# A change to a kernel

A Trainium2 kernel in raw Bass. Each change is traced through the code before it is run; then its result is given, and at the end why.

## The inputs

From the reference program:

~~~python
kernel_name = 'mk_gnn_ffn_d1_gnn_r8_44c12b'
~~~

The reference program's inputs, by name, type and shape:

~~~text
x: float32 [6250, 256]
src: int32 [106250]
dst: int32 [106250]
edge_type_400: int32 [106250]
L0_gnn_rel1: float32 [400, 256]
L0_gnn_W_in1: float32 [256, 256]
L0_gnn_W_out1: float32 [256, 256]
L0_gnn_W_loop1: float32 [256, 256]
L0_gnn_b1: float32 [256]
L0_gnn_rel2: float32 [400, 256]
L0_gnn_W_in2: float32 [256, 256]
L0_gnn_W_out2: float32 [256, 256]
L0_gnn_W_loop2: float32 [256, 256]
L0_gnn_b2: float32 [256]
L0_gnn_res: float32 [1]
L0_gnn_mu_w: float32 [256, 256]
L0_gnn_mu_b: float32 [256]
L0_ffn_Wr: float32 [256, 8]
L0_ffn_br: float32 [8]
L0_ffn_W1: float32 [8, 256, 512]
L0_ffn_b1: float32 [8, 512]
L0_ffn_W2: float32 [8, 512, 256]
L0_ffn_b2: float32 [8, 256]
L0_ffn_gamma: float32 [256]
L0_ffn_beta: float32 [256]
~~~

## The kernel

This version passes the check below. Parts that the changes do not touch are left out, as marked.

~~~python
from contextlib import ExitStack
import concourse.bass as bass
from concourse import mybir
ALU = mybir.AluOpType
# ... lines 5 to 10 stand in the diff
ds = bass.ds
P = 128
NODES, DIM = 6250, 256
DC = DIM // P
CHUNK = 2 * P
CHUNKS = -(-NODES // CHUNK)
NODES_PAD = CHUNKS * CHUNK
EDGES = 106250
HALF = EDGES // 2
GROUP = 4
RING = 16
GROUPS_IN_RING = RING // GROUP
TILES_HALF = -(-HALF // (P * RING)) * RING
TILES = 2 * TILES_HALF
GROUPS = TILES // GROUP
STEPS = TILES // RING
WIN = 64
HOT_ACT = 2
WINDOWS = -(-NODES // WIN)
ACC_W = NODES_PAD
assert NODES - 1 + WIN <= ACC_W
FAR = 16384
RELS = 400
TYPE_ROWS = GROUPS // 2
assert TYPE_ROWS <= P
# ... lines 36 to 42 stand in the diff
TOP = 2
EPS = 1e-5
DEEP = 4
BUFS = 4
CAPACITY = float(-(-NODES * 5 // (4 * EXPERTS)))
def wait_past(eng, sem, value):
    if not isinstance(value, int) or value > 0:
        eng.wait_ge(sem, value)
# ... lines 51 to 54 left out
def over_chunks(eng, *stages, ring=2, deep=None):
# ... lines 56 to 63 left out
    last = max(lag for lag, _ in stages)
# ... lines 65 to 72 left out
class Scope:
# ... lines 74 to 80 left out
    def sb(self, name, shape, dt=F32):
        return self.ctx.enter_context(self.nc.sbuf_tensor(f"{self.name}_{name}", shape, dt))
    def ps(self, name, shape, dt=F32):
        return self.ctx.enter_context(self.nc.psum_tensor(f"{self.name}_{name}", shape, dt))
    def sem(self, name):
        self.sems.append(self.nc.alloc_semaphore(f"{self.name}_{name}"))
        return self.sems[-1]
def rows_of(dram, c):
    return dram[ds(c * CHUNK, CHUNK), :].rearrange("(j p) d -> p j d", p=P)
def product(pe, out, a, b, first=True, last=True):
# ... lines 91 to 102 stand in the diff
        gmin = group_max[:, 0]
        gmax = group_max[:, 1]
        half_at = s.sb("half_at", [P, GROUPS])
        acc_at = s.sb("acc_at", [P, GROUPS])
        span = s.sb("span", [P, GROUPS])
# ... lines 108 to 110 left out
        e_t = s.sb("e_t", [P, BUFS, DC, CHUNK])
        stats = s.sb("stats", [P, BUFS, 2, 6])
        mv = s.sb("mv", [P, BUFS, 2, 2])
        rstd = s.sb("rstd", [P, BUFS, 2])
# ... lines 115 to 120 stand in the diff
        zeroed = s.sem("zeroed")
        chain = s.sem("chain")
        reduced = s.sem("reduced")
        x_in = [s.sem(f"x_in{b}") for b in range(BUFS)]
# ... lines 125 to 132 left out
        block = ctx.enter_context(nc.Block())
        @block.sync
        def _(sp):
            sp.dma_start(dst_i[:], dst_tiles).then_inc(dst_in, 16)
            sp.dma_start(types_i[0:TYPE_ROWS], types.rearrange("(p k) -> p k", p=TYPE_ROWS)).then_inc(types_in, 16)
            sp.dma_start(K["res"][:], res.partition_broadcast(P)).then_inc(res_in, 16)
            sp.dma_start(K["src"][:], src_tiles).then_inc(src_in, 16)
            def load(c, b, n):
                wait_past(sp, emb_done, c + 1 - BUFS)
                sp.dma_start(x_rows[:, b], rows_of(x, c)).then_inc(x_in[b], 16)
            def store(c, b, n):
                sp.wait_ge(emb_done, c + 1)
                sp.dma_start(rows_of(emb, c), e_rows[:, b]).then_inc(stored[b], 16)
                sp.wait_ge(copied, c + 1)
                sp.dma_start(emb_t[ds(c, 1)].rearrange("o p f -> p (o f)"),
                             e_t[:, b].rearrange("p k n -> p (k n)")).then_inc(stored[b], 16)
# ... lines 149 to 154 stand in the diff
        def _(pool):
            pool.memset(K["ident"][:], 0.0).then_inc(consts, 1)
            pool.memset(K["ones_r"][:].bitcast(F32), 1.0).then_inc(consts, 1)
# ... lines 158 to 170 stand in the diff
            pool.partition_all_reduce(group_max[:].rearrange("p h g -> p (h g)"),
                                      row_max[:].rearrange("p h g -> p (h g)"), P,
                                      bass.bass_isa.ReduceOp.max).then_inc(reduced, 1)
            def inverse_deviation(c, b, n):
                pool.wait_ge(mv_done, 2 * c + 2)
                wait_past(pool, emb_done, c + 1 - BUFS)
                pool.tensor_tensor(rstd[:, b], mv[:, b, :, 1], K["eps"][:], ALU.add).then_inc(rstd_done, 1)
                pool.wait_ge(rstd_done, 2 * c + 1)
                pool.tensor_tensor(rstd[:, b], rstd[:, b], K["minus_half"][:, 0:2], ALU.pow).then_inc(rstd_done, 1)
            over_chunks(pool, (0, inverse_deviation), ring=BUFS)
        @block.vector
        def _(dve):
            dve.wait_ge(dst_in, 16)
# ... lines 184 to 189 stand in the diff
                                     ALU.is_lt, ALU.mult).then_inc(chain, 1)
            dve.wait_ge(chain, 4)
            for h, v in enumerate((neg, real)):
                dve.tensor_reduce(row_max[:, h], v[:].rearrange("p (g t) -> p g t", t=GROUP), AX_X,
                                  ALU.max).then_inc(chain, 1)
# ... lines 195 to 202 left out
            def normalize(c, b, n):
# ... lines 204 to 206 left out
                for j in range(2):
                    ins = dve.tensor_scalar(e_rows[:, b, j], x_rows[:, b, j], mv[:, b, j, 0:1],
                                            rstd[:, b, j:j + 1], ALU.subtract, ALU.mult)
# ... lines 210 to 216 stand in the diff
                              gmin.unsqueeze(2).to_broadcast([P, GROUPS, GROUP]), ALU.add).then_inc(chain, 1)
            dve.tensor_tensor(acc_at[:], half_at[:], gmin, ALU.subtract).then_inc(chain, 1)
            dve.tensor_copy(K["half_at"][:], half_at[:]).then_inc(chain, 1)
            dve.wait_ge(chain, 10)
            dve.tensor_copy(K["acc_at"][:], acc_at[:]).then_inc(chain, 1)
# ... lines 222 to 235 stand in the diff
                for k in range(DC):
                    for j in range(2):
                        ins = pe.transpose(tr[b][:, k, j * P:(j + 1) * P],
                                           e_rows[:, b, j, k * P:(k + 1) * P], K["ident"][:])
                ins.then_inc(tr_done, 1)
            over_chunks(pe, (0, transpose), ring=BUFS)
        @block.scalar
        def _(act):
            def copy(c, b, n):
                act.wait_ge(tr_done, c + 1)
                wait_past(act, stored[b], 32 * n)
                act.copy(e_t[:, b], tr[b][:]).then_inc(copied, 1)
            def clear(c, b, n):
# ... lines 249 to 255 stand in the diff
        for lag, stage in stages:
            step = i + (q - lag) // GROUPS_IN_RING
            g = GROUPS_IN_RING * i + q - lag
            if not isinstance(g, int) or 0 <= g < GROUPS:
                stage(g, (q - lag) % GROUPS_IN_RING, step)
    apart = 2 if rolled else STEPS
    for i in range(apart):
        for q in range(GROUPS_IN_RING):
            turn(i, q)
    if rolled:
        with eng.Fori(apart, STEPS) as i:
            for q in range(GROUPS_IN_RING):
# ... lines 268 to 281 stand in the diff
        m_lo = s.sb("m_lo", [P, 2, GROUP, DIM], F32R)
        sel = s.sb("sel", [P, GROUPS_IN_RING, (GROUP + 1) * WIN], F32R)
        sums_sb = s.sb("sums_sb", [WIN, 2, DIM + 2])
        shifted = s.sb("shifted", [P, GROUP])
        win_base = s.sb("win_base", [P, 1])
        rg = [s.ps(f"rg{b}", [P, GROUP, DIM]) for b in range(2)]
        typ = [s.ps(f"typ{b}", [P, GROUP * P]) for b in range(2)]
# ... lines 289 to 297 stand in the diff
        hot_done = s.sem("hot_done")
        distances = s.sem("distances")
        hot_act = s.sem("hot_act")
# ... lines 301 to 312 left out
        win_selected = s.sem("win_selected")
        win_summed = s.sem("win_summed")
        win_added = s.sem("win_added")
# ... lines 316 to 326 stand in the diff
                    pool.indirect_dma_start(xg[:, GROUP * q + t, :], None, nodes,
                                            bass.IndirectOffsetOnAxis(ap=at, axis=0)).then_inc(gathered[q], 16)
            over_groups(pool, (0, gather))
        @block.scalar
# ... lines 331 to 338 stand in the diff
                wait_past(act, summed, g - 1)
                act.copy(m_hi[:, q % 2, :, 0:DIM], rg[q % 2][:]).then_inc(hi_done, 1)
            def distance(g, q, i):
                act.wait_ge(typ_done, g + 1)
                wait_past(act, rel_done, g - 1)
                for c in range(HOT_ACT):
                    act.activation(hot[:, q % 2, c], typ[q % 2][:], ACT.Abs,
                                   bias=K["minus_type"][:, c:c + 1]).then_inc(distances, 1)
            def one_hot(g, q, i):
                for c in range(HOT_ACT):
                    act.wait_ge(distances, HOT_ACT * g + c + 1)
                    ins = act.activation(hot[:, q % 2, c], hot[:, q % 2, c].bitcast(F32), ACT.Relu,
                                         bias=1.0, scale=-1.0)
                ins.then_inc(hot_act, 1)
# ... lines 353 to 357 left out
            with act.If(widest < WIN):
                over_groups(act, (0, distance), (2, high), (0, one_hot), (4, copy_sums))
            with act.Else():
# ... lines 361 to 384 stand in the diff
                dve.wait_ge(rel_done, g + 1)
                dve.tensor_tensor(rg[q % 2][:], xg[:, at, :], rg[q % 2][:], ALU.mult).then_inc(messages, 1)
            def low(g, q, i):
                dve.wait_ge(hi_done, g + 1)
                wait_past(dve, summed, g - 1)
                dve.tensor_tensor(m_lo[:, q % 2], rg[q % 2][:], m_hi[:, q % 2, :, 0:DIM].bitcast(F32),
                                  ALU.subtract).then_inc(lo_done, 1)
            def select(out, dst):
                return dve.tensor_tensor(out, K["node_iota"][:].unsqueeze(1).to_broadcast([P, GROUP, WIN]),
                                         dst.unsqueeze(2).to_broadcast([P, GROUP, WIN]), ALU.is_equal)
            def add(b, base, acc_at, added, counted):
                part = K["acc"][:, ds(acc_at, WIN), :]
                dve.tensor_tensor(part, part, sums_t[b][:, 0:DC, :].rearrange("p k n -> p n k"),
                                  ALU.add).then_inc(added, 1)
                if first:
                    part = K["deg"][:, ds(base, WIN)]
                    dve.tensor_tensor(part, part, sums_t[b][:, DC, :], ALU.add).then_inc(counted, 1)
            def short():
                def one_window(g, q, i):
                    wait_past(dve, summed, g + 1 - GROUPS_IN_RING)
                    select(sel[:, q, 0:GROUP * WIN].rearrange("p (t n) -> p t n", n=WIN),
                           K["dst_rel"][:, ds(GROUP * g, GROUP)]).then_inc(selected, 1)
                def add_window(g, q, i):
                    half_at = 0 if g < GROUPS // 2 else ACC_W
# ... lines 409 to 415 left out
            def long():
# ... lines 417 to 419 left out
                def pick_row(g, q, i):
                    if q % 2 == 0:
                        wait_past(dve, typ_done, g)
                        wait_past(dve, picked, 2 * i + q // 2)
                        dve.tensor_copy(pick[0:TYPE_ROWS], K["ident"][0:TYPE_ROWS, ds(2 * i + q // 2, 1)]
                                        .to_broadcast([TYPE_ROWS, P])).then_inc(picked, 1)
                def all_windows(g, q, i):
                    half_at = dve.value_load(K["half_at"][0:1, ds(g, 1)], min_val=0, max_val=ACC_W)
                    dve.memset(win_base[:], -float(WIN)).then_inc(win_step, 1)
                    with dve.Fori(0, WINDOWS) as w:
                        dve.wait_ge(win_step, g * (2 * WINDOWS + 1) + 2 * w + 1)
                        dve.tensor_scalar(win_base[:], win_base[:], float(WIN), None, ALU.add).then_inc(win_step, 1)
                        dve.wait_ge(win_step, g * (2 * WINDOWS + 1) + 2 * w + 2)
                        dve.tensor_scalar(shifted[:], K["dst"][:, ds(GROUP * g, GROUP)], win_base[:, 0:1], None,
                                          ALU.subtract).then_inc(win_step, 1)
                        dve.wait_ge(win_step, g * (2 * WINDOWS + 1) + 2 * w + 3)
                        select(sel[:, q, 0:GROUP * WIN].rearrange("p (t n) -> p t n", n=WIN), shifted[:]).then_inc(win_selected, 1)
                        dve.wait_ge(win_summed, g * WINDOWS + w + 1)
                        add(0, w * WIN, half_at + w * WIN, win_added, win_deg)
                over_groups(dve, (0, pick_row), (2, message), (0, one_hot), (2, low), (3, all_windows), rolled=True)
                dve.wait_ge(win_added, GROUPS * WINDOWS + 1)
            widest = dve.value_load(K["span"][0:1, 0:1], min_val=0, max_val=2 * FAR)
            with dve.If(widest < WIN):
                short()
            with dve.Else():
# ... lines 445 to 451 stand in the diff
                wait_past(pe, hot_act, g - 1)
                if isinstance(g, int):
                    row = K["ident_r"][0:TYPE_ROWS, g // 2:g // 2 + 1].to_broadcast([TYPE_ROWS, P])
                else:
                    pe.wait_ge(picked, 2 * i + q // 2 + 1)
                    row = pick[0:TYPE_ROWS, :]
                pe.matmul(typ[q % 2][:], row, K["typ"][0:TYPE_ROWS, q % 2 * GROUP * P:(q % 2 + 1) * GROUP * P],
                          start=True, stop=True).then_inc(typ_done, 1)
            def relation_rows(g, q, i):
# ... lines 461 to 471 stand in the diff
                    pe.wait_ge(selected, g + 1)
                    pe.wait_ge(lo_done, g + 1)
                    wait_past(pe, acc_added, g - 1)
                    if first:
                        wait_past(pe, deg_added, g - 1)
                    for t in range(GROUP):
                        lhs = sel[:, q, t * WIN:t * WIN + P]
                        pe.matmul(sums[q % 2][:], lhs, m_hi[:, q % 2, t, :], start=(t == 0), stop=False)
                        ins = pe.matmul(sums[q % 2][:, 0:DIM], lhs, m_lo[:, q % 2, t, :], start=False,
                                        stop=(t == GROUP - 1))
                    ins.then_inc(summed, 1)
                def turn_over(g, q, i):
                    pe.wait_ge(sums_copied, g + 1)
                    for k in range(DC):
                        ins = pe.transpose(sums_t[q % 2][:, k, :], sums_sb[:, q % 2, k * P:(k + 1) * P],
                                           K["ident"][0:WIN, 0:WIN])
                    if first:
                        ins = pe.transpose(sums_t[q % 2][:, DC, :],
                                           sums_sb[:, q % 2, DIM:DIM + 1].to_broadcast([WIN, P]),
                                           K["ident"][0:WIN, 0:WIN])
                    ins.then_inc(turned, 1)
                over_groups(pe, (0, spread_types), (1, relation_rows), (3, one_window), (4, turn_over))
            def long():
                def sum_window(q):
                    for k in range(DC):
                        for part in (m_hi, m_lo):
                            for t in range(GROUP):
                                ins = pe.matmul(sums_t[0][:, k, :], part[:, q % 2, t, k * P:(k + 1) * P],
                                                sel[:, q, t * WIN:(t + 1) * WIN], start=(part is m_hi and t == 0),
                                                stop=(part is m_lo and t == GROUP - 1))
                    if first:
                        for t in range(GROUP):
                            ins = pe.matmul(sums_t[0][:, DC, :], K["ones_r"][:], sel[:, q, t * WIN:(t + 1) * WIN],
# ... lines 505 to 522 left out
def phase_dense(nc, K, layer, prev_t, next_t, next_rows, W_in, W_out, W_loop, b, tail=None):
    first = layer == 0
    with ExitStack() as ctx:
# ... lines 526 to 530 left out
        rows = work[:, 1].rearrange("p b (j d) -> p b j d", j=2)
# ... lines 532 to 589 left out
        def part(k, c):
# ... lines 591 to 593 left out
        block = ctx.enter_context(nc.Block())
        def low_part(eng, h, c, b):
            eng.wait_ge(scaled_hi, 2 * c + h + 1)
            wait_past(eng, lin_done, c - 1)
            eng.tensor_tensor(scaled[1][:, b, h], sums(h, c).rearrange("p n k -> p k n"),
                              scaled[0][:, b, h].bitcast(F32), ALU.subtract).then_inc(scaled_lo[h], 1)
        @block.sync
        def _(sp):
# ... lines 602 to 611 left out
            def load(c, b, n, d, m):
                wait_past(sp, h_done, c + 1 - DEEP)
                sp.dma_start(prev[:, d].rearrange("p k n -> p (k n)"),
                             prev_t[ds(c, 1)].rearrange("o p f -> p (o f)")).then_inc(prev_in[d], 16)
# ... lines 616 to 623 left out
            def store_rows(c, b, n, d, m):
                sp.wait_ge(rows_done, c + 1)
                sp.dma_start(rows_of(next_rows, c), rows[:, b]).then_inc(rows_out[b], 16)
            def store_x2(c, b, n, d, m):
# ... lines 628 to 630 left out
                sp.dma_start(rows_of(xl_dram, c), rows[:, b]).then_inc(rows_out[b], 16)
# ... lines 632 to 642 left out
        def _(pool):
            def previous_low(c, b, n, d, m):
                pool.wait_ge(prev_hi, c + 1)
                wait_past(pool, lin_done, c - 1)
                pool.tensor_tensor(prev_parts[1][:, b], prev[:, d], prev_parts[0][:, b].bitcast(F32),
                                   ALU.subtract).then_inc(prev_lo, 1)
# ... lines 649 to 676 left out
        def _(dve):
# ... lines 678 to 693 left out
                dve.scalar_tensor_tensor(h_t[:, b], h_t[:, b], K["res"][:, 0:1], prev[:, d], ALU.mult,
                                         ALU.add).then_inc(h_done, 1)
# ... lines 696 to 705 left out
            def normalize(c, b, n, d, m):
# ... lines 707 to 709 left out
                for j in range(2):
                    ins = dve.tensor_scalar(rows[:, b, j], x2[:, b, j], mv[:, b, j, 0:1], rstd[:, b, j:j + 1],
# ... lines 712 to 725 left out
        def _(pe):
            pe.wait_ge(w_split, 2)
            def linear(c, b, n, d, m):
# ... lines 729 to 732 left out
                for o in range(DC):
# ... lines 734 to 737 left out
                    for h in range(2):
                        for k in range(DC):
                            ins = product(pe, lin[b][:, o, :], [v[:, h, k, cols] for v in w],
                                          [v[:, b, h, k] for v in scaled], False, h == 1 and k == DC - 1)
                ins.then_inc(lin_done, 1)
            def to_rows(c, b, n, d, m):
                pe.wait_ge(h_done, c + 1)
                wait_past(pe, rows_done, c - 1)
                for j in range(2):
                    for k in range(DC):
                        ins = pe.transpose(tr[b][:, j, k * P:(k + 1) * P], h_t[:, b, k, j * P:(j + 1) * P],
                                           K["ident"][:])
                ins.then_inc(tr_done, 1)
            def project(c, b, n, d, m):
                pe.wait_ge(h_lo, c + 1)
                wait_past(pe, x2_done, c - 1)
                for j in range(2):
                    for k in range(DC):
                        ins = product(pe, mu[b][:, j, :], [v[:, k, j * P:(j + 1) * P] for v in h_parts],
                                      [v[:, 3, k, :] for v in w], k == 0, k == DC - 1)
                ins.then_inc(mu_done, 1)
            def to_columns(c, b, n, d, m):
                pe.wait_ge(rows_done, c + 1)
                wait_past(pe, cols_hi, c - 1)
                for k in range(DC):
                    for j in range(2):
                        ins = pe.transpose(tr[b][:, k, j * P:(j + 1) * P], rows[:, b, j, k * P:(k + 1) * P],
# ... lines 765 to 771 left out
        def _(act):
# ... lines 773 to 826 left out
def phase_ffn(nc, K, x2_dram, xl_dram, W1, b1, W2, b2, gamma, beta, out):
    with ExitStack() as ctx:
        s = Scope(nc, ctx, "ffn")
        U = TOP * HC
        area = K["in_deg"][:]
        used = 0
        def carve(*shape, part):
# ... lines 834 to 837 left out
            at = part[:, used:used + size]
# ... lines 839 to 863 left out
        one = s.sb("one", [P, 8])
# ... lines 865 to 903 left out
        block = ctx.enter_context(nc.Block())
        @block.sync
        def _(sp):
            sp.dma_start(affine[:, 0], gamma.partition_broadcast(P)).then_inc(small_in, 16)
            sp.dma_start(affine[:, 1], beta.partition_broadcast(P)).then_inc(small_in, 16)
            sp.wait_ge(top_ready, 1)
            chosen = [sp.value_load(top_i[0:1, k:k + 1], min_val=0, max_val=EXPERTS - 1) for k in range(TOP)]
            for k, e in enumerate(chosen):
                sp.dma_start(w1_raw[:, k], W1[ds(e, 1)].rearrange("o (c p) f -> p (o c) f", p=P)).then_inc(w1_in[k], 16)
                sp.dma_start(b1_sb[:, k], b1[ds(e, 1)].rearrange("o (c p) -> p (o c)", p=P),
                             allow_slow_non_contiguous=True).then_inc(b1_in, 16)
            for k, e in enumerate(chosen):
                sp.dma_start(w2_raw[:, k], W2[ds(e, 1)].rearrange("o (c p) d -> p (o c) d", p=P)).then_inc(experts_in, 16)
                sp.dma_start(b2_sb[:, k], b2[ds(e, 1)].rearrange("o d -> (o d)").partition_broadcast(P)).then_inc(experts_in, 16)
            def load(c, b, n):
                wait_past(sp, o_done, c - 1)
                sp.dma_start(xl[:, b], rows_of(xl_dram, c)).then_inc(rows_in[b], 16)
                sp.dma_start(x2[:, b], rows_of(x2_dram, c)).then_inc(rows_in[b], 16)
            def store(c, b, n):
                sp.wait_ge(o_done, c + 1)
                sp.dma_start(rows_of(out, c), o[:, b]).then_inc(stored[b], 16)
            over_chunks(sp, (0, load), (2, store))
            for k in range(2):
                sp.wait_ge(stored[k], 16 * ((CHUNKS + 1 - k) // 2))
        @block.gpsimd
        def _(pool):
            pool.wait_ge(small_in, 32)
            pool.wait_ge(weighted, 4)
            def add_bias(c, b, n):
                pool.wait_ge(rows_in[b], 32 * (n + 1))
                pool.tensor_tensor(xl[:, b], xl[:, b], affine[:, 2].unsqueeze(1).to_broadcast([P, 2, DIM]),
                                   ALU.add).then_inc(biased, 1)
                pool.tensor_tensor(x2[:, b], x2[:, b], affine[:, 1].unsqueeze(1).to_broadcast([P, 2, DIM]),
                                   ALU.add).then_inc(biased, 1)
            def inverse_deviation(c, b, n):
                pool.wait_ge(mv_done, 2 * c + 2)
                wait_past(pool, z_done, 2 * c - 2)
                pool.tensor_tensor(rstd[:, b], mv[:, b, :, 1], K["eps"][:], ALU.add).then_inc(rstd_done, 1)
                pool.wait_ge(rstd_done, 2 * c + 1)
                pool.tensor_tensor(rstd[:, b], rstd[:, b], K["minus_half"][:, 0:2], ALU.pow).then_inc(rstd_done, 1)
            over_chunks(pool, (0, add_bias), (0, inverse_deviation))
        @block.vector
        def _(dve):
            links = 0
            def link(ins):
                nonlocal links
                links += 1
                ins.then_inc(routed, 1)
# ... lines 952 to 954 left out
            dve.tensor_copy(mean_b, mean[:].unsqueeze(2).to_broadcast([P, DC, P])).then_inc(mean_ready, 1)
            dve.wait_ge(logits_done, 1)
            link(dve.tensor_tensor(lg[:], route[:, 0:EXPERTS], K["br"][:], ALU.add))
            def softmax(turn):
                link(dve.tensor_reduce(one[:, 0:1], lg[:], AX_X, ALU.max))
                dve.tensor_scalar(lg[:], lg[:], one[:, 0:1], None, ALU.subtract).then_inc(shifted, 1)
# ... lines 961 to 972 left out
            dve.tensor_tensor(lg[:, 0:1], top[:, 1:2], top[:, 0:1], ALU.subtract).then_inc(shifted, 1)
# ... lines 974 to 977 left out
            for k in range(TOP):
                dve.wait_ge(w1_hi, k + 1)
                dve.tensor_tensor(w1[1][:, k], w1_raw[:, k], w1[0][:, k].bitcast(F32), ALU.subtract).then_inc(w1_lo, 1)
            dve.wait_ge(experts_in, 64)
            for k in range(TOP):
                dve.tensor_scalar(w2_raw[:, k], w2_raw[:, k], w_top[:, k:k + 1], None, ALU.mult).then_inc(weighted, 1)
            dve.tensor_scalar(affine[:, 2], b2_sb[:, 0], w_top[:, 0:1], None, ALU.mult).then_inc(weighted, 1)
            dve.wait_ge(weighted, 3)
            dve.scalar_tensor_tensor(affine[:, 2], b2_sb[:, 1], w_top[:, 1:2], affine[:, 2], ALU.mult,
                                     ALU.add).then_inc(weighted, 1)
            def w2_low(c, *place):
                if isinstance(c, int) and c == 0:
                    dve.wait_ge(w2_split, 1)
                    dve.tensor_tensor(w2[1], w2_raw, w2[0].bitcast(F32), ALU.subtract).then_inc(w2_split, 1)
            def low(half):
                def stage(c, b, n):
                    dve.wait_ge(hid_hi, 2 * c + half + 1)
                    at = slice(half * U // 2, (half + 1) * U // 2)
                    dve.tensor_tensor(hid[1][:, b, at], full[:, half], hid[0][:, b, at].bitcast(F32),
                                      ALU.subtract).then_inc(hid_lo, 1)
                return stage
            def moments(c, b, n):
                dve.wait_ge(down_done, c + 1)
                dve.wait_ge(biased, 2 * c + 2)
                dve.tensor_tensor(y[:, b], down[b][:], xl[:, b], ALU.add).then_inc(y_done, 1)
# ... lines 1003 to 1008 left out
            def finish(c, b, n):
                dve.wait_ge(rstd_done, 2 * c + 2)
                for j in range(2):
                    dve.tensor_scalar(y[:, b, j], y[:, b, j], mv[:, b, j, 0:1], rstd[:, b, j:j + 1],
                                      ALU.subtract, ALU.mult).then_inc(z_done, 1)
                dve.wait_ge(z_done, 2 * c + 2)
                dve.tensor_tensor(y[:, b], y[:, b], affine[:, 0].unsqueeze(1).to_broadcast([P, 2, DIM]),
                                  ALU.mult).then_inc(g_done, 1)
                dve.wait_ge(g_done, c + 1)
                wait_past(dve, stored[b], 16 * n)
                dve.tensor_tensor(o[:, b], y[:, b], x2[:, b], ALU.add).then_inc(o_done, 1)
            over_chunks(dve, (2, moments), (0, low(0)), (2, finish), (0, low(1)), (0, w2_low))
        @block.tensor
        def _(pe):
            pe.wait_ge(mean_ready, 1)
            for k in range(DC):
                ins = pe.matmul(route[:, 0:EXPERTS], mean_b[:, k], K["wr"][:, k], start=(k == 0), stop=(k == DC - 1))
            ins.then_inc(logits_done, 1)
            def widen(c, b, n):
                for u in range(U):
                    if isinstance(c, int) and c == 0 and u % HC == 0:
                        pe.wait_ge(w1_lo, u // HC + 1)
                    wait_past(pe, gelu_done, U * c + u - 3)
                    for k in range(DC):
                        ins = product(pe, up[u % 4][:, 0:CHUNK],
                                      [w[:, u // HC, k, (u % HC) * P:(u % HC + 1) * P] for w in w1],
                                      [K["ln_parts"][:, part, ds(c, 1), k].rearrange("p o n -> p (o n)") for part in range(2)],
                                      k == 0, k == DC - 1)
                    ins.then_inc(up_done, 1)
            def narrow(c, b, n):
                pe.wait_ge(hid_lo, 2 * c + 2)
                wait_past(pe, y_done, c - 1)
                if isinstance(c, int) and c == 0:
                    pe.wait_ge(w2_split, 2)
                for j in range(2):
                    for u in range(U):
                        ins = product(pe, down[b][:, j, :], [h[:, b, u, j * P:(j + 1) * P] for h in hid],
                                      [w[:, u // HC, u % HC] for w in w2],
                                      u == 0, u == U - 1)
                ins.then_inc(down_done, 1)
            over_chunks(pe, (0, widen), (1, narrow))
        @block.scalar
        def _(act):
            for turn in range(2):
                act.wait_ge(shifted, turn + 1)
                act.activation(ex[:], lg[:], ACT.Exp).then_inc(exp_done, 1)
            act.wait_ge(shifted, 3)
            act.activation(ex[:, 0:1], lg[:, 0:1], ACT.Exp).then_inc(exp_done, 1)
            for k in range(TOP):
                act.wait_ge(w1_in[k], 16)
                act.copy(w1[0][:, k], w1_raw[:, k]).then_inc(w1_hi, 1)
            act.wait_ge(b1_in, 16 * TOP)
            def w2_high(c, *place):
                if isinstance(c, int) and c == 0:
                    act.wait_ge(weighted, 2)
                    act.copy(w2[0], w2_raw).then_inc(w2_split, 1)
            def gelu(half):
                def stage(c, b, n):
                    wait_past(act, hid_lo, 2 * c + half - 1)
                    for v in range(U // 2):
                        u = half * U // 2 + v
                        act.wait_ge(up_done, U * c + u + 1)
                        act.activation(full[:, half, v], up[u % 4][:, 0:CHUNK], ACT.Gelu,
                                       bias=b1_sb[:, u // HC, u % HC:u % HC + 1]).then_inc(gelu_done, 1)
                return stage
            def high(half):
                def stage(c, b, n):
                    act.wait_ge(gelu_done, U * c + (half + 1) * U // 2)
                    wait_past(act, down_done, c - 1)
                    act.copy(hid[0][:, b, half * U // 2:(half + 1) * U // 2], full[:, half]).then_inc(hid_hi, 1)
                return stage
            over_chunks(act, (0, gelu(0)), (0, high(0)), (0, gelu(1)), (0, high(1)), (0, w2_high))
def build(nc, a, out):
    emb = nc.dram_tensor("emb", [NODES_PAD, DIM], F32, kind="Internal").ap()
# ... lines 1083 to 1088 stand in the diff
        K = {}
        def keep(name, shape, dt=F32):
            K[name] = ctx.enter_context(nc.sbuf_tensor(name, shape, dt))
        for name, shape, alias, alias_shape in (("acc", [P, 2 * ACC_W, DC], "ln_parts", [P, 2, CHUNKS, DC, CHUNK]),
                                                ("deg", [P, ACC_W], "in_deg", [P, ACC_W])):
            at = -(-nc.sbuf_base // 32) * 32
            keep(name, shape)
            K[alias] = nc.alloc_sbuf_tensor_at(alias, alias_shape, F32R, offset=at)
            assert nc.sbuf_base == at + 4 * shape[1] * (shape[2] if len(shape) == 3 else 1)
        keep("ident", [P, P])
        keep("ones_r", [P, P], F32R)
# ... lines 1100 to 1105 stand in the diff
        keep("node_iota", [P, WIN])
        keep("res", [P, 1])
        keep("node_sums", [P, DC, CHUNKS])
        with ExitStack() as edge_tables:
            for name, shape, dt in (("dst", [P, TILES], F32), ("dst_rel", [P, TILES], F32),
                                    ("acc_at", [P, GROUPS], I32),
# ... lines 1112 to 1122 stand in the diff
                    a["L0_gnn_b2"], (a["x"], a["L0_gnn_mu_w"], a["L0_gnn_mu_b"], x2, xl, a["L0_ffn_Wr"],
                                          a["L0_ffn_br"]))
        phase_ffn(nc, K, x2, xl, *(a["L0_ffn_" + n] for n in ("W1", "b1", "W2", "b2", "gamma", "beta")),
                  out)
def kernel(**inputs):
# ... lines 1128 to 1138 left out
    arrays["src"] = np.ascontiguousarray(by_tiles(arrays["src"], 0).T)
    arrays["edge_type_400"] = by_tiles(arrays["edge_type_400"], 0).reshape(-1)
    arrays["dst"] = np.ascontiguousarray(by_tiles(arrays["dst"], FAR).T)
# ... lines 1142 to 1150 left out
~~~

## The check

Each version is built for the chip and then run in the instruction-level simulator with its race detector on. The run must end, and the outputs must be finite and agree with the reference within bounds. A version can fail by a data race, a semaphore race, a deadlock, NaN or inf, wrong values, a read of memory that it has not written, or a refusal by the build. The simulator fills memory that was never written with NaN and refuses most reads of bytes that still belong to an earlier tile.

## Change 1, to the kernel above

~~~diff
--- before.py
+++ after.py
@@ -5,6 +5,7 @@
 ACT = mybir.ActivationFunctionType
 F32 = mybir.dt.float32
 I32 = mybir.dt.int32
+I16 = mybir.dt.int16
 U32 = mybir.dt.uint32
 F32R = mybir.dt.float32r
 AX_X = mybir.AxisListType.X
@@ -36,7 +37,8 @@
 FULL = RELS // P
 REST = RELS - FULL * P
 RCHUNKS = FULL + 1
-assert 0 < REST and 2 * REST <= P
+STRIP = P // GROUP
+assert 0 < 2 * REST == STRIP
 HID = 512
 HC = HID // P
 EXPERTS = 8
@@ -91,12 +93,14 @@
     pe.matmul(out, a[1], b[0], start=first, stop=False)
     pe.matmul(out, a[0], b[1], start=False, stop=False)
     return pe.matmul(out, a[0], b[0], start=False, stop=last)
-def phase_setup(nc, K, x, dst_tiles, src_tiles, res, emb, emb_t, types):
+def phase_setup(nc, K, x, dst_tiles, src_tiles, res, emb, emb_t, types, types_16):
     with ExitStack() as ctx:
         s = Scope(nc, ctx, "set")
         dst_i = s.sb("dst_i", [P, TILES], I32)
         neg = s.sb("neg", [P, TILES])
         types_i = s.sb("types_i", [P, 2 * GROUP * P], I32)
+        types_h = s.sb("types_h", [P, 2 * GROUP * P], I16)
+        rows = s.sb("rows", [P, 3], I32)
         real = s.sb("real", [P, TILES])
         row_max = s.sb("row_max", [P, 2, GROUPS])
         group_max = s.sb("group_max", [P, 2, GROUPS])
@@ -115,6 +119,8 @@
         tr = [s.ps(f"tr{b}", [P, DC, CHUNK]) for b in range(BUFS)]
         dst_in = s.sem("dst_in")
         types_in = s.sem("types_in")
+        types_cast = s.sem("types_cast")
+        types_out = s.sem("types_out")
         res_in = s.sem("res_in")
         src_in = s.sem("src_in")
         consts = s.sem("consts")
@@ -149,6 +155,7 @@
             over_chunks(sp, (0, load), (3, store), ring=BUFS)
             sp.wait_ge(res_in, 16)
             sp.wait_ge(src_in, 16)
+            sp.wait_ge(types_out, 16 * GROUP)
             for b in range(BUFS):
                 sp.wait_ge(stored[b], 32 * -(-(CHUNKS - b) // BUFS))
         @block.gpsimd
@@ -158,13 +165,14 @@
             pool.iota(K["type_of"][:], [[P, RCHUNKS]], base=0, channel_multiplier=1,
                       allow_small_or_imprecise_dtypes=True).then_inc(consts, 1)
             pool.memset(K["minus_half"][:], -0.5).then_inc(consts, 1)
+            pool.iota(rows[:, 0:1], [[0, 1]], base=0, channel_multiplier=1).then_inc(consts, 1)
             pool.memset(K["eps"][:], EPS).then_inc(consts, 1)
             pool.memset(K["zeros"][:], 0.0).then_inc(consts, 1)
             pool.iota(K["node_iota"][:], [[1, WIN]], base=0, channel_multiplier=0,
                       allow_small_or_imprecise_dtypes=True).then_inc(consts, 1)
             pool.iota(half_at[:], [[ACC_W, 2], [0, GROUPS // 2]], base=0, channel_multiplier=0,
                       allow_small_or_imprecise_dtypes=True).then_inc(consts, 1)
-            pool.wait_ge(consts, 8)
+            pool.wait_ge(consts, 9)
             pool.affine_select(out=K["ident"][:], in_=K["ident"][:], compare_op=ALU.not_equal, fill=1.0,
                                base=0, pattern=[[-1, P]], channel_multiplier=1).then_inc(consts, 1)
             pool.wait_ge(chain, 6)
@@ -184,6 +192,7 @@
             dve.tensor_copy(K["dst"][:], dst_i[:]).then_inc(chain, 1)
             dve.wait_ge(types_in, 16)
             dve.tensor_copy(K["typ"][0:TYPE_ROWS], types_i[0:TYPE_ROWS]).then_inc(chain, 1)
+            dve.tensor_copy(types_h[0:TYPE_ROWS], types_i[0:TYPE_ROWS]).then_inc(types_cast, 1)
             dve.wait_ge(chain, 1)
             dve.tensor_scalar(neg[:], K["dst"][:], -1.0, None, ALU.mult).then_inc(chain, 1)
             dve.scalar_tensor_tensor(real[:], K["dst"][:], float(FAR), K["dst"][:],
@@ -210,7 +219,7 @@
                 ins.then_inc(emb_done, 1)
             over_chunks(dve, (0, moments), (1, normalize), ring=BUFS)
             dve.wait_ge(reduced, 1)
-            dve.wait_ge(consts, 9)
+            dve.wait_ge(consts, 10)
             dve.tensor_tensor(span[:], gmax, gmin, ALU.add).then_inc(chain, 1)
             dve.tensor_tensor(K["dst_rel"][:].rearrange("p (g t) -> p g t", t=GROUP),
                               K["dst"][:].rearrange("p (g t) -> p g t", t=GROUP),
@@ -222,14 +231,18 @@
             dve.tensor_reduce(span_max[:], span[:], AX_X, ALU.max).then_inc(chain, 1)
             dve.wait_ge(chain, 12)
             dve.tensor_copy(K["span"][:], span_max[:]).then_inc(chain, 1)
-            dve.tensor_scalar(K["type_of"][32:64, FULL:], K["type_of"][32:64, FULL:], -32.0, None,
-                              ALU.add).then_inc(chain, 1)
-            dve.wait_ge(chain, 14)
+            dve.tensor_scalar(rows[:, 1:2], rows[:, 0:1], REST - 1, None, ALU.bitwise_and).then_inc(chain, 1)
+            dve.tensor_scalar(rows[:, 2:3], rows[:, 0:1], REST, None, ALU.bitwise_and).then_inc(chain, 1)
+            dve.wait_ge(chain, 15)
+            dve.tensor_scalar(K["type_of"][:, FULL:], rows[:, 1:2], float(FULL * P), None, ALU.add).then_inc(chain, 1)
+            dve.tensor_scalar(K["is_low"][:], rows[:, 2:3], 1.0 / REST, None, ALU.mult).then_inc(chain, 1)
+            dve.tensor_scalar(K["is_high"][:], rows[:, 2:3], 0.0, None, ALU.is_equal).then_inc(chain, 1)
+            dve.wait_ge(chain, 18)
             dve.tensor_scalar(K["minus_type"][:], K["type_of"][:], -1.0, None, ALU.mult).then_inc(chain, 1)
             dve.tensor_copy(K["ident_r"][:], K["ident"][:]).then_inc(chain, 1)
         @block.tensor
         def _(pe):
-            pe.wait_ge(consts, 9)
+            pe.wait_ge(consts, 10)
             def transpose(c, b, n):
                 pe.wait_ge(emb_done, c + 1)
                 wait_past(pe, copied, c + 1 - BUFS)
@@ -249,7 +262,13 @@
                 for h in range(2):
                     act.copy(K["acc"][:, ds(h * ACC_W + c * CHUNK, CHUNK), :], K["zeros"][:]).then_inc(zeroed, 1)
                 act.copy(K["deg"][:, ds(c * CHUNK, CHUNK)], K["zeros"][:, :, 0]).then_inc(zeroed, 1)
-            act.wait_ge(consts, 8)
+            act.wait_ge(types_cast, 1)
+            for t in range(GROUP):
+                act.dma_start(types_16[ds(t, 1)].rearrange("o (r k) -> r (o k)", r=TYPE_ROWS)
+                              .rearrange("r (h e) -> r h e", h=2),
+                              types_h[0:TYPE_ROWS].rearrange("r (h t e) -> r h t e", h=2, t=GROUP)[:, :, t, :])\
+                   .then_inc(types_out, 16)
+            act.wait_ge(consts, 9)
             over_chunks(act, (0, copy), (0, clear), ring=BUFS)
 def over_groups(eng, *stages, rolled=False):
     def turn(i, q):
@@ -268,14 +287,16 @@
                 turn(i, q)
     for t in range(max(lag for lag, _ in stages)):
         turn(STEPS + t // GROUPS_IN_RING, t % GROUPS_IN_RING)
-def phase_edges(nc, K, layer, nodes, rel):
+def phase_edges(nc, K, layer, nodes, rel, types):
     first = layer == 0
     with ExitStack() as ctx:
         s = Scope(nc, ctx, f"edge{layer}")
         rel_hi = s.sb("rel_hi", [P, RCHUNKS, DIM], F32R)
-        rel_lo = s.sb("rel_lo", [P, FULL, DIM], F32R)
+        rel_lo = s.sb("rel_lo", [P, RCHUNKS, DIM], F32R)
         pick = s.sb("pick", [P, P], F32R)
-        hot = s.sb("hot", [P, 2, RCHUNKS, GROUP * P], F32R)
+        rest = s.sb("rest", [P, GROUPS_IN_RING // 2, 2, P], I16)
+        hot = s.sb("hot", [P, 2, FULL, GROUP * P], F32R)
+        hot_rest = s.sb("hot_rest", [P, 2, P], F32R)
         xg = s.sb("xg", [P, RING, DIM])
         rel_sb = xg[:, RING - RCHUNKS:RING, :]
         m_hi = s.sb("m_hi", [P, 2, GROUP, DIM + 2], F32R)
@@ -289,9 +310,9 @@
         small = [s.ps(f"small{b}", [P, 512]) for b in range(2)]
         sums = [v[:, 0:DIM + 2] for v in small]
         sums_t = [v[:, 512 - (DC + 1) * WIN:].rearrange("p (k n) -> p k n", n=WIN) for v in small]
-        rel_zero = s.sem("rel_zero")
         rel_in = s.sem("rel_in")
         rel_split = s.sem("rel_split")
+        rest_in = [s.sem(f"rest_in{b}") for b in range(2)]
         picked = s.sem("picked")
         typ_done = s.sem("typ_done")
         gathered = [s.sem(f"gathered{q}") for q in range(GROUPS_IN_RING)]
@@ -316,11 +337,20 @@
         win_deg = s.sem("win_deg")
         passed = s.sem("passed")
         block = ctx.enter_context(nc.Block())
+        @block.sync
+        def _(sp):
+            def load(g, q, i):
+                if q % 2 == 0:
+                    wait_past(sp, hot_done, g + 2 - GROUPS_IN_RING)
+                    sp.dma_start(rest[:, q // 2].rearrange("p a e -> p (a e)"),
+                                 types[:, ds(g * P, 2 * P)].unsqueeze(1).to_broadcast([GROUP, STRIP, 2 * P]))\
+                      .then_inc(rest_in[q // 2], 16)
+            over_groups(sp, (0, load))
         @block.gpsimd
         def _(pool):
             def gather(g, q, i):
                 if isinstance(g, int) and g == GROUPS_IN_RING - 1:
-                    pool.wait_ge(rel_split, 3)
+                    pool.wait_ge(rel_split, 4)
                 wait_past(pool, messages, g + 1 - GROUPS_IN_RING)
                 for t in range(GROUP):
                     at = K["src"][:, GROUP * g + t:GROUP * g + t + 1]
@@ -331,8 +361,7 @@
         def _(act):
             act.dma_start(rel_sb[:, 0:FULL, :], rel[0:FULL * P, :].rearrange("(c p) d -> p c d", p=P))\
                .then_inc(rel_in, 16)
-            act.wait_ge(rel_zero, 1)
-            for at in (0, 32):
+            for at in range(0, P, REST):
                 act.dma_start(rel_sb[at:at + REST, FULL, :], rel[FULL * P:RELS, :]).then_inc(rel_in, 16)
             def high(g, q, i):
                 act.wait_ge(messages, g + 1)
@@ -361,24 +390,27 @@
                 over_groups(act, (0, distance), (2, high), (0, one_hot), rolled=True)
         @block.vector
         def _(dve):
-            dve.memset(rel_sb[:, FULL, :], 0.0).then_inc(rel_zero, 1)
             dve.memset(sel[:].bitcast(F32), 0.0).then_inc(filled, 1)
             dve.memset(m_hi[:, :, :, DIM:].bitcast(F32), 0.0).then_inc(filled, 1)
             dve.wait_ge(filled, 2)
             dve.memset(m_hi[:, :, :, DIM:DIM + 1].bitcast(F32), 1.0).then_inc(filled, 1)
-            dve.wait_ge(rel_in, 48)
+            dve.wait_ge(rel_in, 16 * (1 + P // REST))
             dve.tensor_copy(rel_hi[:], rel_sb).then_inc(rel_split, 1)
             dve.wait_ge(rel_split, 1)
-            dve.tensor_tensor(rel_lo[:], rel_sb[:, 0:FULL, :], rel_hi[:, 0:FULL, :].bitcast(F32),
-                              ALU.subtract).then_inc(rel_split, 1)
-            dve.tensor_tensor(rel_hi[32:32 + REST, FULL, :], rel_sb[32:32 + REST, FULL, :],
-                              rel_hi[32:32 + REST, FULL, :].bitcast(F32), ALU.subtract).then_inc(rel_split, 1)
+            dve.tensor_tensor(rel_lo[:], rel_sb, rel_hi[:].bitcast(F32), ALU.subtract).then_inc(rel_split, 1)
+            dve.wait_ge(rel_split, 2)
+            dve.tensor_scalar(rel_sb[:, FULL, :], rel_lo[:, FULL, :].bitcast(F32), K["is_low"][:], None,
+                              ALU.mult).then_inc(rel_split, 1)
+            dve.wait_ge(rel_split, 3)
+            dve.scalar_tensor_tensor(rel_hi[:, FULL, :], rel_hi[:, FULL, :].bitcast(F32), K["is_high"][:],
+                                     rel_sb[:, FULL, :], ALU.mult, ALU.add).then_inc(rel_split, 1)
             def one_hot(g, q, i):
                 dve.wait_ge(distances, HOT_ACT * (g + 1))
-                for c in range(HOT_ACT, RCHUNKS):
-                    ins = dve.tensor_scalar(hot[:, q % 2, c], typ[q % 2][:], K["type_of"][:, c:c + 1], None,
-                                            ALU.is_equal)
-                ins.then_inc(hot_done, 1)
+                for c in range(HOT_ACT, FULL):
+                    dve.tensor_scalar(hot[:, q % 2, c], typ[q % 2][:], K["type_of"][:, c:c + 1], None, ALU.is_equal)
+                dve.wait_ge(rest_in[q // 2], 16 * (i + 1))
+                dve.tensor_scalar(hot_rest[:, q % 2], rest[:, q // 2, q % 2], K["type_of"][:, FULL:], None,
+                                  ALU.is_equal).then_inc(hot_done, 1)
             def message(g, q, i):
                 at = slice(GROUP * q, GROUP * (q + 1))
                 dve.wait_ge(gathered[q], 16 * GROUP * (i + 1))
@@ -445,7 +477,7 @@
                 long()
         @block.tensor
         def _(pe):
-            pe.wait_ge(rel_split, 3)
+            pe.wait_ge(rel_split, 4)
             pe.wait_ge(filled, 3)
             def spread_types(g, q, i):
                 wait_past(pe, hot_done, g - 1)
@@ -461,11 +493,16 @@
                 pe.wait_ge(hot_done, g + 1)
                 pe.wait_ge(hot_act, g + 1)
                 wait_past(pe, lo_done, g - 1)
-                for t in range(GROUP):
-                    for c in range(RCHUNKS):
-                        for part in (rel_hi, rel_lo) if c < FULL else (rel_hi,):
-                            ins = pe.matmul(rg[q % 2][:, t, :], hot[:, q % 2, c, t * P:(t + 1) * P], part[:, c, :],
-                                            start=(c == 0 and part is rel_hi), stop=(c == FULL))
+                for tiles in ((0, 2), (1, 3)):
+                    for t in tiles:
+                        strip = slice(t * STRIP, (t + 1) * STRIP)
+                        pe.matmul(rg[q % 2][:, t, :], hot_rest[strip, q % 2, :], rel_hi[strip, FULL, :],
+                                  start=True, stop=False)
+                    for t in tiles:
+                        for c in range(FULL):
+                            for part in (rel_hi, rel_lo):
+                                ins = pe.matmul(rg[q % 2][:, t, :], hot[:, q % 2, c, t * P:(t + 1) * P], part[:, c, :],
+                                                start=False, stop=(c == FULL - 1 and part is rel_lo))
                 ins.then_inc(rel_done, 1)
             def short():
                 def one_window(g, q, i):
@@ -1083,6 +1120,7 @@
     emb_t = nc.dram_tensor("emb_t", [CHUNKS, P, DC * CHUNK], F32, kind="Internal").ap()
     h = nc.dram_tensor("h", [NODES_PAD, DIM], F32, kind="Internal").ap()
     h_t = nc.dram_tensor("h_t", [CHUNKS, P, DC * CHUNK], F32, kind="Internal").ap()
+    types_16 = nc.dram_tensor("types_16", [GROUP, GROUPS * P], I16, kind="Internal").ap()
     x2 = nc.dram_tensor("x2", [NODES_PAD, DIM], F32, kind="Internal").ap()
     xl = nc.dram_tensor("xl", [NODES_PAD, DIM], F32, kind="Internal").ap()
     with ExitStack() as ctx:
@@ -1100,6 +1138,8 @@
         keep("ident_r", [P, P], F32R)
         keep("type_of", [P, RCHUNKS])
         keep("minus_type", [P, RCHUNKS])
+        keep("is_low", [P, 1])
+        keep("is_high", [P, 1])
         keep("minus_half", [P, 2])
         keep("eps", [P, 2])
         keep("zeros", [P, CHUNK, DC])
@@ -1112,11 +1152,11 @@
                                     ("half_at", [P, GROUPS], I32), ("span", [P, 1], I32),
                                     ("src", [P, TILES], I32), ("typ", [P, 2 * GROUP * P], F32R)):
                 K[name] = edge_tables.enter_context(nc.sbuf_tensor(name, shape, dt))
-            phase_setup(nc, K, a["x"], a["dst"], a["src"], a["L0_gnn_res"], emb, emb_t, a["edge_type_400"])
-            phase_edges(nc, K, 0, emb, a["L0_gnn_rel1"])
+            phase_setup(nc, K, a["x"], a["dst"], a["src"], a["L0_gnn_res"], emb, emb_t, a["edge_type_400"], types_16)
+            phase_edges(nc, K, 0, emb, a["L0_gnn_rel1"], types_16)
             phase_dense(nc, K, 0, emb_t, h_t, h, a["L0_gnn_W_in1"], a["L0_gnn_W_out1"], a["L0_gnn_W_loop1"],
                         a["L0_gnn_b1"])
-            phase_edges(nc, K, 1, h, a["L0_gnn_rel2"])
+            phase_edges(nc, K, 1, h, a["L0_gnn_rel2"], types_16)
         keep("wr", [P, DC, EXPERTS])
         keep("br", [P, EXPERTS])
         phase_dense(nc, K, 1, h_t, None, None, a["L0_gnn_W_in2"], a["L0_gnn_W_out2"], a["L0_gnn_W_loop2"],
~~~

### Trace

**Step 1, the hunks in order.**
- Constants: `I16`; `STRIP = P // GROUP`; `assert 0 < 2 * REST == STRIP`.
- Setup buffers: `types_h` int16 [P,1024], `rows` int32 [P,3]; semaphores `types_cast`, `types_out`.
- SP tail: wait on `types_out`, `16 * GROUP`.
- Pool: one more iota, so `consts` waits go 8→9 and 9→10 (Pool, DVE, PE, ACT).
- DVE setup: int16 cast; bit operations on `rows`; `type_of[:, FULL:]`, `is_low`, `is_high`; `chain` waits 15 and 18.
- ACT setup: four DMAs from `types_h` to DRAM `types_16`.
- Edge buffers: `rel_lo` 3→4 chunks, `hot` 4→3 chunks, new `rest`, `hot_rest`; `rel_zero` out, `rest_in[2]` in.
- New SP block in the edge phase; `rel_split` waits 3→4; eight strip DMAs; new split chain; new one-hot; new matmul order over `rg`.
- `build`: `types_16`, `is_low`, `is_high`, changed call arguments.

**Step 2, constants.** HALF = 53125, so TILES_HALF = 26·16 = 416, TILES = 832, GROUPS = 208, STEPS = 52, TYPE_ROWS = 104. FULL = 3, REST = 16, RCHUNKS = 4, STRIP = 32. The chained assert reads 0 < 32 == 32 and holds.

**Step 3, `consts`.** Increments: ident 1, ones_r 2, type_of 3, minus_half 4, rows 5, eps 6, zeros 7, node_iota 8, half_at 9, then affine_select 10. The waits `pool.wait_ge(consts, 9)`, `act.wait_ge(consts, 9)` and the 10s on DVE and PE each equal a full total, so no partial count is used.

**Step 4, `chain`.** dst 1, typ 2, neg 3, real 4, row_max 5 and 6 (Pool waits for 6, unchanged). The int16 cast increments `types_cast` only. After `reduced`: span 7, dst_rel 8, acc_at 9, half_at 10, acc_at copy 11, span_max 12, span copy 13. The two bit operations give 14 and 15, and `dve.wait_ge(chain, 15)` precedes the readers of `rows`. Then 16, 17, 18, and the wait for 18 precedes `minus_type`. The counts agree.

**Step 5, the values of those operands.** `rows[:,0]` = p. Column 1 = p & 15, column 2 = p & 16. `type_of[:,3]` = 384 + (p & 15). `is_low` = 1 where p mod 32 ≥ 16; `is_high` is its complement. Inputs and outputs of the bitwise operations are int32, and the immediates are the Python integers 15 and 16. The Trainium skill ("DVE: scalar operands, raw-bit mode...") says an immediate is a raw 32-bit pattern in bit mode, so an integer encoding is needed. The code passes ints here and `float(...)` for the arithmetic operations, which suits that. How the builder encodes them is not printed.

**Step 6, `types_16`.** Row r of `types_i` holds 1024 types as (h, t, e), with group 2r + h. The destination for tile t is row t, position r·256 + h·128 + e = g·128 + e. Both DMA sides are [104, 2, 128]. ACT waits `types_cast` 1 first. Could the next phase read early? The four DMAs total 64 and `sp.wait_ge(types_out, 16 * GROUP)` asks for 64 before the block ends, so the data has landed.

**Step 7, can ACT's wait block setup?** `types_cast` comes from DVE straight after `types_in`, and nothing before it on DVE needs ACT. No cycle.

**Step 8, relation tables.** DMAs at partitions 0, 16, ..., 112 fill all 128 rows of chunk 3, which replaces the removed memset and its `rel_zero` wait. `rel_in` = 16·(1+8) = 144, matching `16 * (1 + P // REST)`. Then copy (1), wait 1; `rel_lo` over four chunks (2), wait 2; `rel_sb` chunk 3 = low·is_low (3), wait 3; `rel_hi` chunk 3 = high·is_high + that (4). Each read after write on DVE has its wait. `rel_sb` aliases xg tiles 12..15, which the gather of g = 3 overwrites; it waits `rel_split` 4. PE also waits 4. Rows 0–15 of each strip hold high parts, 16–31 low parts.

**Step 9, SP loads of `rest`.** At g = 0 and g = 2 the thresholds g − 2 are −2 and 0, so no wait. At g = 4 it waits `hot_done` 2, so groups 0 and 1 (the slot's readers) are done. At g = 206 it waits 204, covering groups 202 and 203, and reads columns up to 206·128 + 256 = 26624, the exact width. `rest_in[q // 2]` rises once per step; DVE waits 16(i+1). A second load on one semaphore needs `hot_done` from an operation that already waited for the first, so no two are in flight together. In the rolled long path `i` is a register expression, as in the `gathered[q]` wait.

**Step 10, shapes of that DMA.** Destination is [128, 256]; source is [4, 32, 256] with a zero step. Element counts agree at 32768, and source order (t, s) matches partition 32t + s. Does the builder demand equal shapes? The printed lines do not settle it, so it remains a risk. The destination partition stays in dim 0, which is the legal form. Each element is named once on the destination.

**Step 11, `hot_rest`.** Slot q%2 was last read by group g − 2. ACT's `distance` waits `rel_done` g − 1, and DVE waits `distances` 2(g+1) afterwards, so the overwrite is ordered. `hot` chunk 2 has no increment of its own; the later `hot_rest` operation on the strictly FIFO DVE queue carries it. int16 input with an fp32 pointer scalar is legal, and values up to 399 are exact.

**Step 12, PSUM.** `rg[b]` spans two banks: tiles 0, 1 in the first and 2, 3 in the second. Suspicion: does a `start=True` clear an open group? Order: start t=0 (bank A), start t=2 (bank B), complete 0 and 2, then start t=1 (A) and t=3 (B). Each start finds its bank's other group finished, and clearing bits leaves data. Row tiles 0 and 64 run together into different banks, as do 32 and 96. "PSUM — Partial Sum Buffer" warns about different row tiles in one bank; `for tiles in ((0, 2), (1, 3))` avoids that, with full-array matmuls between the pairs. Every start covers M = 128, thus all quadrants. Start partition 96 is a listed row tile position in "TensorE: Matmul & The Clock Gate". The last matmul of t=3 carries `rel_done`, and matmuls complete in order.

**Step 13, space in the edge phase.** Kept: acc 102400, deg 25600, three [P,P] tensors 1536, zeros 2048, node_iota 256, node_sums 224, eight small 256, tables 15744 without span: 148064. Phase: rel 8192, pick 512, rest 1024, hot 12288, hot_rest 1024, xg 16384, m_hi 8256, m_lo 8192, sel 5120, sums_sb 2080, small 64: 63136. Total 211200 against about 212800. The phase shrank by 1024 while kept tensors grew 64, so it fits. Setup grows about 2 KiB from a far smaller phase. The dense phases gain 64 bytes; their buffers are left out.

**Step 14, weighing.** No ordering or arithmetic fault was found. The riskiest new access is the broadcast DMA into `rest`: its reuse is closed by `wait_past(sp, hot_done, g + 2 - GROUPS_IN_RING)`, while its unequal shapes rest on the builder. Next are the 32-row matmuls at partition 96 and the integer immediates; a failure would most likely be a build refusal. The forecast is a pass.

Verdict before the run: it passes the check (chance of passing: 77 in 100).

### Result

The version failed with a data race.

~~~text
PsumBankConflict: PSUM bank conflict (core 0): PE WRITE(edge0_rg0) and the earlier PE WRITE(edge0_rg0) both use PSUM bank 0, partitions 0-31, and nothing orders them: the earlier instruction is PE instruction #103 and engine PE is only synchronized with PE instructions through #101. PSUM collision: two Tensor Engine matmuls from different row tiles (stationary operands at SBUF partitions 0 and 32, tiling mode 32x128) write the same PSUM bank quadrant (partitions 0-127 and 0-127) without ordering. The PE array runs different row tiles of one tiling mode concurrently; on trn2 this is NRT error 1004 (PSUM_COLLISION) at 4 or more fp32 columns per matmul and silently wrong sums at 1-2 columns.
Prior Instruction I-15463 :  PE Matmult wait:S[edge0_hot_act]>=1 out=[dt.float32@edge0_rg0_set:[[1024, 128], [1, 256]]] in=[dt.float32r@edge0_rel_hi_set+768:[[1024, 32], [1, 256]], dt.float32r@edge0_hot_rest_set:[[256, 32], [1, 128]]] start_tensor_calc=True stop_tensor_calc=False tile_size=(32, 128) tile_position=(0, 0) 
Current Instruction I-15477 :  PE Matmult out=[dt.float32@edge0_rg0_set+256:[[1024, 128], [1, 256]]] in=[dt.float32r@edge0_rel_hi_set+33536:[[1024, 32], [1, 256]], dt.float32r@edge0_hot_rest_set+8192:[[256, 32], [1, 128]]] start_tensor_calc=True stop_tensor_calc=False tile_size=(32, 128) tile_position=(32, 0) 
~~~

## Trying a fix

The message names two writes into bank 0 of `edge0_rg0`: I-15463, the strip matmul of t = 0 at stationary partition 0, and I-15477, offset 256, the strip matmul of t = 1 at partition 32. The `((0, 2), (1, 3))` order puts two strips and 2·3·2 = 12 full-array matmuls first, so t = 1 comes 14 later, which fits. Those full-array matmuls are only queue order: PE is synchronized through #101, the earlier strip is #103. Step 12 counted them as a separation. The change's `hot_rest[strip, ...]` matmuls set it off; tiles 2 and 3 repeat the slip in the other bank. A repair can supply a completion wait between the pairs. The increment on the t = 2 strip covers t = 0 as well, because matmuls complete in order, and needs no wait for the full-array matmuls.

~~~diff
--- before.py
+++ after.py
@@ -314,4 +314,5 @@
         rel_split = s.sem("rel_split")
         rest_in = [s.sem(f"rest_in{b}") for b in range(2)]
+        strips_done = s.sem("strips_done")
         picked = s.sem("picked")
         typ_done = s.sem("typ_done")
@@ -495,8 +496,12 @@
                 wait_past(pe, lo_done, g - 1)
                 for tiles in ((0, 2), (1, 3)):
+                    if tiles[0] == 1:
+                        pe.wait_ge(strips_done, g + 1)
                     for t in tiles:
                         strip = slice(t * STRIP, (t + 1) * STRIP)
-                        pe.matmul(rg[q % 2][:, t, :], hot_rest[strip, q % 2, :], rel_hi[strip, FULL, :],
-                                  start=True, stop=False)
+                        ins = pe.matmul(rg[q % 2][:, t, :], hot_rest[strip, q % 2, :], rel_hi[strip, FULL, :],
+                                        start=True, stop=False)
+                    if tiles[0] == 0:
+                        ins.then_inc(strips_done, 1)
                     for t in tiles:
                         for c in range(FULL):
~~~

Each group raises `strips_done` once and PE waits for g + 1 before t = 1 and t = 3, so the earlier strip of either bank has completed. PE itself issued the increment before the wait, so no deadlock arises, and the next increment follows the wait. Reuse of `rg` two groups later is ordered through `lo_done`. The remaining risks are one more semaphore and a second fault behind the first, such as the wrong values or later phases not yet reached. Chance of passing: 82 in 100.

The patched version passed the check.

The run confirms that the wait on `strips_done` ends the reported conflict, that nothing fails behind it, and that the broadcast load and the integer immediates build; the patched version was not run on a chip. The patch cures the fault: t = 1 and t = 3 now start after both earlier strips have completed. It gives up only PE's freedom to run on past that point before those strips complete. The strips, int16 types and smaller `hot` stay.

## Why change 1 failed

The rule is in the PSUM page and the message: different row tiles may not access one bank at the same time, and software must order them. That full-array matmuls in between do not count as that order comes from the message alone.

Before the change, the rest of the relations was a full-array matmul over all 128 rows of `hot[:, q % 2, c, ...]`, so the writers of an `rg` bank shared one row tile and queue order was enough.

Chip harm is unclear: an overlap would collide, but matmuls start and complete in program order and twelve full-array ones lie between.

The trace in hindsight. Step 12 went wrong. It found the right place and cited the PSUM page's warning, then closed it with "`for tiles in ((0, 2), (1, 3))` avoids that, with full-array matmuls between the pairs." It was assumed, without a rule, that intervening matmuls of another tiling mode order one row tile against another in one bank.

Listing each bank's strip matmuls would have shown it: those of the first bank start at partitions 0 and 32, those of the second at 64 and 96. Between them the failing version prints no wait, which the patched version supplies.

Step 14's "No ordering or arithmetic fault was found" falls with it, and its riskiest access, the `rest` broadcast, was the wrong choice: the patched version keeps it and passes. The byte sum of step 13 and the semaphore counts of steps 3, 4, 8 and 9 recount correctly.

To carry over. When a matmul is split into row strips, list for every PSUM bank the tiling mode and the start partition of the stationary operand of each writer. If two row tiles of one tiling mode write the same quadrants of a bank, look for a wait that covers the completion of the earlier one, and do not accept full-array matmuls in between as the ordering.
